# A change to a kernel

A Trainium2 kernel in Tile. Each change is traced through the code before it is run; then its result is given, and at the end why.

## The inputs

From the reference program:

~~~python
kernel_name = 'mk_seq_preln_d1_jaxref_r4_85541d'
_drawn_inputs = setup_inputs
def setup_inputs(seed: int=0):
    np.random.seed(seed)
    _w = jnp.asarray
    def _L0_attn_setup():
        import jax, jax.numpy as jnp
        import numpy as np
        B, T, D, H = (64, 128, 256, 256)
        key = jax.random.key(seed)
        k1, k2, k3 = jax.random.split(key, 3)
        scale = 0.02
        return {'x': jax.random.normal(k1, (B, T, D), dtype=jnp.float32), 'Wi': jax.random.normal(k2, (H, D), dtype=jnp.float32) * scale, 'bi': jnp.zeros((H,), dtype=jnp.float32), 'Wh': jax.random.normal(k3, (H, H), dtype=jnp.float32) * scale, 'bh': jnp.zeros((H,), dtype=jnp.float32)}
    _L0_attn_in = _L0_attn_setup()
    def _L0_ffn_setup():
        import jax, jax.numpy as jnp
        import numpy as np
        B, T, D = (4, 512, 256)
        H, DH, E, SEL = (8, 64, 5, 2)
        def _topk_mask(logits, k):
            _, idx = jax.lax.top_k(logits, k)
            return jnp.sum(jax.nn.one_hot(idx, logits.shape[-1], dtype=logits.dtype), axis=-2)
        key = jax.random.key(seed)
        ks = jax.random.split(key, 7)
        s = 0.02
        x = jax.random.normal(ks[0], (B, T, D), dtype=jnp.float32)
        Wq = jax.random.normal(ks[1], (D, H * DH), dtype=jnp.float32) * s
        Wk = jax.random.normal(ks[2], (D, H * DH), dtype=jnp.float32) * s
        Ws = jax.random.normal(ks[3], (D, H * E), dtype=jnp.float32) * s
        Wd = jax.random.normal(ks[4], (D, H * E), dtype=jnp.float32) * s
        Wv = jax.random.normal(ks[5], (E, D, DH), dtype=jnp.float32) * s
        Wo = jax.random.normal(ks[6], (E, DH, D), dtype=jnp.float32) * s
        return {'x': x, 'Wq': Wq, 'Wk': Wk, 'Ws': Ws, 'Wd': Wd, 'Wv': Wv, 'Wo': Wo}
    _L0_ffn_in = _L0_ffn_setup()
    _d = {'L0_attn_x': _L0_attn_in['x'], 'L0_attn_Wi': _L0_attn_in['Wi'], 'L0_attn_bi': _L0_attn_in['bi'], 'L0_attn_Wh': _L0_attn_in['Wh'], 'L0_attn_bh': _L0_attn_in['bh'], 'L0_ffn_Wq': _L0_ffn_in['Wq'], 'L0_ffn_Wk': _L0_ffn_in['Wk'], 'L0_ffn_Ws': _L0_ffn_in['Ws'], 'L0_ffn_Wd': _L0_ffn_in['Wd'], 'L0_ffn_Wv': _L0_ffn_in['Wv'], 'L0_ffn_Wo': _L0_ffn_in['Wo']}
    _x0 = _d['L0_attn_x']
    _d['L0_attn_x'] = jax.random.normal(jax.random.fold_in(jax.random.key(seed), 1), (2, 2048, 256), dtype=_x0.dtype)
    del _x0
    return _d
def setup_inputs(seed=0):
    import zlib
    import numpy as np
    out = dict(_drawn_inputs(seed))
    spreads = {'L0_attn_bi': (0.0, 0.1), 'L0_attn_bh': (0.0, 0.1)}
    factors = {'L0_ffn_Wq': 8.0,
     'L0_ffn_Wk': 8.0,
     'L0_ffn_Ws': 7.448,
     'L0_ffn_Wd': 5.795,
     'L0_ffn_Wv': 2.752,
     'L0_ffn_Wo': 2.773}
    for name, (base, spread) in spreads.items():
        noise = np.random.default_rng([zlib.crc32(name.encode()), seed]).standard_normal(out[name].shape)
        drawn = base * np.exp(spread * noise) if base else spread * noise
        out[name] = jnp.asarray(drawn.astype(out[name].dtype))
    for name, factor in factors.items():
        out[name] = (out[name] * factor).astype(out[name].dtype)
    return out
~~~

## The kernel

This version passes the check below.

~~~python
from contextlib import ExitStack
import concourse.bass as bass
import concourse.tile as tile
from concourse import mybir
from concourse.masks import make_identity
from concourse._compat import with_exitstack
F32 = mybir.dt.float32
I32 = mybir.dt.int32
AF = mybir.ActivationFunctionType
ALU = mybir.AluOpType
AX = mybir.AxisListType
P = 128
EPS = 1e-5
PSUM = bass.MemoryType.PSUM
@with_exitstack
def rnn_then_switchhead_kernel(
    ctx: ExitStack,
    tc: tile.TileContext,
    x: bass.AP,
    WiT: bass.AP,
    bi: bass.AP,
    WhT: bass.AP,
    bh: bass.AP,
    Wq: bass.AP,
    Wk: bass.AP,
    Ws: bass.AP,
    Wd: bass.AP,
    Wv: bass.AP,
    Wo: bass.AP,
    out: bass.AP,
):
    nc = tc.nc
    B, T, D = x.shape
    E, _, DH = Wv.shape
    H = Wq.shape[1] // DH
    KC = D // P
    NCH = T // P
    NP = H // 2
    QB = 512
    NQ = T // QB
    QS = QB // P
    ED = E * DH
    HE = H * E
    SCALE = float(DH) ** -0.5
    const = ctx.enter_context(tc.tile_pool(name="const", bufs=1))
    keep = ctx.enter_context(tc.tile_pool(name="keep", bufs=1))
    rw = ctx.enter_context(ExitStack())
    rconst = rw.enter_context(tc.tile_pool(name="rconst", bufs=1))
    xt = []
    for c in range(NCH):
        t = rconst.tile([P, B, D], F32, tag=f"x{c}", name=f"x{c}")
        xt.append(t)
    dram = ctx.enter_context(tc.tile_pool(name="dram", bufs=1, space=bass.MemoryType.DRAM))
    x1d = dram.tile([NCH, P, B, D], F32, name="x1d")
    xvd = dram.tile([B, NCH // 4, P, 4, DH, E], F32, name="xvd")
    def load_x(c):
        nc.sync.dma_start(
            out=xt[c], in_=x.rearrange("b (n s) d -> s n b d", s=NCH)[c]
        )
    load_x(0)
    wi = rconst.tile([P, KC, D], F32, name="wi")
    wh = rconst.tile([P, KC, D], F32, name="wh")
    bias = rconst.tile([P, 2, KC], F32, name="bias")
    bsum = rconst.tile([P, KC], F32, name="bsum")
    nc.scalar.dma_start(out=wi, in_=WiT.rearrange("(c p) h -> p c h", p=P))
    nc.scalar.dma_start(out=wh, in_=WhT.rearrange("(c p) h -> p c h", p=P))
    with nc.allow_non_contiguous_dma(reason="two columns of biases"):
        nc.scalar.dma_start(out=bias[:, 0, :], in_=bi.rearrange("(c p) -> p c", p=P))
        nc.scalar.dma_start(out=bias[:, 1, :], in_=bh.rearrange("(c p) -> p c", p=P))
    nc.vector.tensor_tensor(bsum, bias[:, 0, :], bias[:, 1, :], ALU.add)
    ident = const.tile([P, P], F32, name="ident")
    make_identity(nc, ident)
    for c in range(1, NCH):
        load_x(c)
    wsd = const.tile([P, KC, 2 * HE], F32, name="wsd")
    nc.scalar.dma_start(out=wsd[:, :, 0:HE], in_=Ws.rearrange("(c p) g -> p c g", p=P))
    nc.scalar.dma_start(out=wsd[:, :, HE:], in_=Wd.rearrange("(c p) g -> p c g", p=P))
    wq = const.tile([P, KC, H * DH], F32, name="wq")
    wk = const.tile([P, KC, H * DH], F32, name="wk")
    wv = const.tile([P, KC, E, DH], F32, name="wv")
    wo = const.tile([P, (ED + P - 1) // P, D], F32, name="wo")
    nc.sync.dma_start(out=wq, in_=Wq.rearrange("(c p) h -> p c h", p=P))
    nc.sync.dma_start(out=wk, in_=Wk.rearrange("(c p) h -> p c h", p=P))
    for kc in range(KC):
        nc.sync.dma_start(
            out=wv[:, kc], in_=Wv[:, kc * P : (kc + 1) * P, :].rearrange("e p k -> p e k")
        )
    wo_rows = Wo.rearrange("e k d -> (e k) d")
    o_chunks = [(i, min(P, ED - i)) for i in range(0, ED, P)]
    for i, (r0, n) in enumerate(o_chunks):
        nc.sync.dma_start(out=wo[0:n, i, :], in_=wo_rows[r0 : r0 + n, :])
    fold = const.tile([P, DH], F32, name="fold")
    nc.vector.tensor_tensor(fold, ident[:, 0:DH], ident[:, DH:P], ALU.add)
    ones32 = const.tile([P, 32], F32, name="ones32")
    nc.vector.memset(ones32, 1.0)
    lower = const.tile([P, E, E], F32, name="lower")
    nc.vector.memset(lower, 0.0)
    for e in range(1, E):
        nc.vector.memset(lower[:, e, 0:e], 1.0)
    xn2T = keep.tile([P, KC, B, T], F32, name="xn2T")
    gates_all = keep.tile([P, NCH, B, 2 * HE], F32, name="gates_all")
    gates = [gates_all[:, c] for c in range(NCH)]
    def layer_norm(pool, dst, src, nm):
        st = pool.tile([P, B, 6], F32, tag="ln_st", name=f"st{nm}")
        mv = pool.tile([P, B, 2], F32, tag="ln_mv", name=f"mv{nm}")
        for b in range(B):
            nc.vector.bn_stats(st[:, b, :], src[:, b, :])
            nc.vector.bn_aggr(mv[:, b, :], st[:, b, :])
        v = pool.tile([P, B], F32, tag="ln_v", name=f"v{nm}")
        nc.vector.tensor_scalar(v, mv[:, :, 1], EPS, None, ALU.add)
        half = pool.tile([P, B], I32, tag="ln_i", name=f"i{nm}")
        nc.vector.tensor_scalar(half, v.bitcast(I32), 1, None, ALU.logical_shift_right)
        y = pool.tile([P, B], I32, tag="ln_y", name=f"y{nm}")
        nc.vector.tensor_scalar(y, half, -1.0, float(0x5F3759DF), ALU.mult, ALU.add)
        y = y.bitcast(F32)
        for n in range(4):
            a = pool.tile([P, B], F32, tag="ln_a", name=f"a{nm}_{n}")
            nc.vector.scalar_tensor_tensor(a, y, -0.5, y, ALU.mult, ALU.mult)
            h = pool.tile([P, B], F32, tag="ln_h", name=f"h{nm}_{n}")
            nc.vector.tensor_tensor(h, a, v, ALU.mult)
            z = pool.tile([P, B], F32, tag="ln_z", name=f"z{nm}_{n}")
            nc.vector.scalar_tensor_tensor(z, h, 1.5, y, ALU.add, ALU.mult)
            y = z
        for b in range(B):
            nc.vector.tensor_scalar(
                dst[:, b, :],
                src[:, b, :],
                mv[:, b, 0:1],
                y[:, b : b + 1],
                ALU.subtract,
                ALU.mult,
            )
    S = NCH
    NS = P
    rst = rw.enter_context(tc.tile_pool(name="rst", bufs=1))
    xi = rst.tile([P, KC, S, B, NS], F32, name="xi")
    hs = rst.tile([P, KC, S, B, NS], F32, name="hs")
    ends = rst.tile([P, KC, B, NS + 1], F32, name="ends")
    ones = rst.tile([P, 1], F32, name="ones")
    nc.vector.memset(ends, 0.0)
    nc.vector.memset(ones, 1.0)
    with tc.tile_pool(name="prep", bufs=2) as pp, tc.tile_pool(
        name="lna", bufs=3
    ) as lnp, tc.tile_pool(name="ps_xi", bufs=4, space=PSUM) as ps_xi, tc.tile_pool(
        name="ps_t", bufs=2, space=PSUM
    ) as ps_t:
        for c in range(NCH):
            xn = pp.tile([P, B, D], F32, tag="xn", name=f"xn{c}")
            layer_norm(lnp, xn, xt[c], f"a{c}")
            tp = ps_t.tile([P, KC, B, P], F32, tag="tp", name=f"tpa{c}")
            for kc in range(KC):
                for b in range(B):
                    nc.tensor.transpose(
                        tp[:, kc, b, :], xn[:, b, kc * P : (kc + 1) * P], ident
                    )
            xnT = pp.tile([P, KC, B, P], F32, tag="xnT", name=f"xnT{c}")
            nc.vector.tensor_copy(xnT, tp)
            for mc in range(KC):
                px = ps_xi.tile([P, B, P], F32, tag="px", name=f"px{c}_{mc}")
                for kc in range(KC):
                    nc.tensor.matmul(
                        px.rearrange("p b n -> p (b n)"),
                        lhsT=wi[:, kc, mc * P : (mc + 1) * P],
                        rhs=xnT[:, kc].rearrange("p b n -> p (b n)"),
                        start=kc == 0,
                        stop=kc == KC - 1,
                    )
                nc.scalar.activation(
                    xi[:, mc, c], px, AF.Identity, bias=bsum[:, mc : mc + 1]
                )
    TOL = 4 * 2.0**-23
    with tc.tile_pool(name="step", bufs=3) as sp, tc.tile_pool(
        name="ps_h", bufs=1, space=PSUM
    ) as ps_h, tc.tile_pool(name="ps_c", bufs=1, space=PSUM) as ps_c:
        def run(nm, from_zero, keep_states):
            prev = None if from_zero else (lambda kc, b: ends[:, kc, b, 0:NS])
            for s in range(S):
                dst = {}
                if keep_states:
                    h = hs[:, :, s]
                elif s == S - 1:
                    h = ends[:, :, :, 1:]
                else:
                    h = sp.tile([P, KC, B, NS], F32, tag="h", name=f"h{nm}_{s}")
                for b in range(B):
                    if prev is None:
                        for mc in range(KC):
                            nc.scalar.activation(h[:, mc, b, :], xi[:, mc, s, b, :], AF.Tanh)
                        continue
                    ph = [
                        ps_h.tile([P, NS], F32, tag=f"ph{b}_{mc}", name=f"ph{nm}_{s}_{b}_{mc}")
                        for mc in range(KC)
                    ]
                    pre = sp.tile([P, KC, NS], F32, tag=f"pre{b}", name=f"pre{nm}_{s}_{b}")
                    for mc in range(KC):
                        for kc in range(KC):
                            nc.tensor.matmul(
                                ph[mc],
                                lhsT=wh[:, kc, mc * P : (mc + 1) * P],
                                rhs=prev(kc, b),
                                start=kc == 0,
                                stop=kc == KC - 1,
                            )
                        nc.vector.tensor_tensor(
                            pre[:, mc, :], ph[mc], xi[:, mc, s, b, :], ALU.add
                        )
                        nc.scalar.activation(h[:, mc, b, :], pre[:, mc, :], AF.Tanh)
                prev = lambda kc, b, h=h: h[:, kc, b, :]
        run("a", True, False)
        run("b", False, True)
        N = KC * B * NS
        off = sp.tile([P, KC, B, NS], F32, tag="off", bufs=1, name="off")
        nc.vector.tensor_tensor(off, hs[:, :, S - 1], ends[:, :, :, 1:], ALU.subtract)
        good = sp.tile([P, KC, B, NS], F32, tag="good", bufs=1, name="good")
        nc.vector.tensor_scalar(good, off, TOL, None, ALU.is_le)
        nc.vector.scalar_tensor_tensor(good, off, -TOL, good, ALU.is_ge, ALU.mult)
        count = sp.tile([P, 1], F32, tag="count", bufs=1, name="count")
        nc.vector.tensor_reduce(count, good.rearrange("p c b n -> p (c b n)"), AX.X, ALU.add)
        pc = ps_c.tile([1, 1], F32, tag="pc", name="pc")
        nc.tensor.matmul(pc, lhsT=count, rhs=ones, start=True, stop=True)
        again = sp.tile([1, 1], I32, tag="again", bufs=1, name="again")
        nc.vector.tensor_scalar(again, pc, float(P * N) - 0.5, None, ALU.is_lt)
        flag = nc.values_load(again[0:1, 0:1], min_val=0, max_val=1)
        with tc.If(flag > 0):
            with tc.For_i(0, NS - 2, 1):
                nc.vector.tensor_copy(ends[:, :, :, 1:], hs[:, :, S - 1])
                run("c", False, True)
    with tc.tile_pool(name="rnn", bufs=2) as rp, tc.tile_pool(
        name="ln", bufs=3
    ) as lnp, tc.tile_pool(name="ps_tb", bufs=2, space=PSUM) as ps_t, tc.tile_pool(
        name="ps_g", bufs=2, space=PSUM
    ) as ps_g:
        def after(c):
            x1 = xt[c]
            xn = rp.tile([P, B, D], F32, tag="xn2", name=f"xn2_{c}")
            gl = rp.tile([P, B, 2 * HE], F32, tag="gl", name=f"gl{c}")
            def residual():
                tp = ps_t.tile([P, B, KC, P], F32, tag="tp", name=f"tpb{c}")
                for b in range(B):
                    for kc in range(KC):
                        nc.tensor.transpose(
                            tp[:, b, kc, :],
                            hs[:, kc, c, b, :],
                            ident,
                        )
                nc.vector.tensor_tensor(
                    x1, x1, tp.rearrange("p b c d -> p b (c d)"), ALU.add
                )
                nc.sync.dma_start(out=x1d[c], in_=x1)
            def norm():
                layer_norm(lnp, xn, x1, f"b{c}")
            def turn():
                tp = ps_t.tile([P, KC, B, P], F32, tag="tp", name=f"tpc{c}")
                for kc in range(KC):
                    for b in range(B):
                        nc.tensor.transpose(
                            tp[:, kc, b, :], xn[:, b, kc * P : (kc + 1) * P], ident
                        )
                nc.vector.tensor_copy(xn2T[:, :, :, c * P : (c + 1) * P], tp)
            def logits():
                pg = ps_g.tile([P, B, 2 * HE], F32, tag="pg", name=f"pg{c}")
                for b in range(B):
                    for kc in range(KC):
                        nc.tensor.matmul(
                            pg[:, b, :],
                            lhsT=xn2T[:, kc, b, c * P : (c + 1) * P],
                            rhs=wsd[:, kc, :],
                            start=kc == 0,
                            stop=kc == KC - 1,
                        )
                nc.vector.tensor_copy(gl, pg)
            def choose():
                G = B * 2 * H
                g = gl.rearrange("p b (h e) -> p (b h) e", e=E)
                other = g.unsqueeze(2).to_broadcast([P, G, E, E])
                own = g.unsqueeze(3).to_broadcast([P, G, E, E])
                gt = rp.tile([P, G, E, E], F32, tag="gt", bufs=1, name=f"gt{c}")
                eq = rp.tile([P, G, E, E], F32, tag="eq", bufs=1, name=f"eq{c}")
                nc.vector.tensor_tensor(gt, other, own, ALU.is_gt)
                nc.vector.tensor_tensor(eq, other, own, ALU.is_equal)
                eqf = eq.rearrange("p g e f -> p g (e f)")
                nc.vector.tensor_tensor(
                    eqf,
                    eqf,
                    lower.rearrange("p e f -> p (e f)").unsqueeze(1).to_broadcast([P, G, E * E]),
                    ALU.mult,
                )
                nc.vector.tensor_tensor(gt, gt, eq, ALU.add)
                rank = rp.tile([P, G, E], F32, tag="rank", name=f"rank{c}")
                nc.vector.tensor_reduce(rank, gt, AX.X, ALU.add)
                nc.vector.tensor_scalar(
                    gates[c].rearrange("p b (h e) -> p (b h) e", e=E),
                    rank,
                    1.5,
                    None,
                    ALU.is_lt,
                )
                sg = rp.tile([P, B, HE], F32, tag="sg", name=f"sg{c}")
                nc.scalar.activation(sg, gl[:, :, 0:HE], AF.Sigmoid)
                nc.vector.tensor_tensor(
                    gates[c][:, :, 0:HE], gates[c][:, :, 0:HE], sg, ALU.mult
                )
            return [residual, norm, turn, logits, choose]
        for c in range(NCH):
            for f in after(c):
                f()
    rw.close()
    U_T = NCH // 4
    LAG = U_T + 2
    RING = 2 * (LAG + 1) + 2
    big = ctx.enter_context(tc.tile_pool(name="big", bufs=1))
    ap = ctx.enter_context(tc.tile_pool(name="attn", bufs=2))
    ps_s = ctx.enter_context(tc.tile_pool(name="ps_s", bufs=2, space=PSUM))
    ps_o = ctx.enter_context(tc.tile_pool(name="ps_o", bufs=1, space=PSUM))
    ps_m = ctx.enter_context(tc.tile_pool(name="ps_m", bufs=2, space=PSUM))
    def misc(shape, nm):
        return ps_m.tile(shape, F32, tag="m", name=nm)
    heads = [(b, h) for b in range(B) for h in range(H)]
    units = [(i, n) for i in range(len(heads)) for n in range(NQ)]
    NT = len(units) * U_T
    k_of, v_of, q_of, xq_of, y_of = {}, {}, {}, {}, {}
    ring, m_of, mm_of, mx_of, top_of, o_of, den_of = {}, {}, {}, {}, {}, {}, {}
    HC = NCH // 2
    def keys(i, part):
        b, h = heads[i]
        if part == 0:
            k_of[i] = ap.tile([P, HC, P], F32, tag="k", name=f"k{i}")
        pk = misc([P, HC // 2, P], f"pk{i}_{part}")
        c0 = part * HC
        xc = xn2T[:, :, b, :].rearrange("p k (c o n) -> p k c o n", o=2, n=P)
        for kc in range(KC):
            for o in range(2):
                nc.tensor.matmul(
                    pk[o * DH : (o + 1) * DH],
                    lhsT=wk[:, kc, h * DH : (h + 1) * DH],
                    rhs=xc[:, kc, c0 // 2 : (c0 + HC) // 2, o, :],
                    start=kc == 0,
                    stop=kc == KC - 1,
                )
        nc.scalar.copy(k_of[i][:, c0 // 2 : (c0 + HC) // 2, :], pk)
    def queries(i, part):
        b, h = heads[i]
        pq = misc([P, QB], f"pq{i}_{part}")
        for kc in range(KC):
            for o in range(2):
                n = 2 * part + o
                nc.tensor.matmul(
                    pq[o * DH : (o + 1) * DH, :],
                    lhsT=wq[:, kc, h * DH : (h + 1) * DH],
                    rhs=xn2T[:, kc, b, n * QB : (n + 1) * QB],
                    start=kc == 0,
                    stop=kc == KC - 1,
                )
        q = ap.tile([P, QB], F32, tag="q", name=f"q{i}_{part}")
        qs = ap.tile([P, QB], F32, tag="qs", name=f"qs{i}_{part}")
        nc.scalar.mul(q, pq, SCALE)
        nc.sync.dma_start(out=qs[0:DH, :], in_=q[DH:P, :])
        nc.sync.dma_start(out=qs[DH:P, :], in_=q[0:DH, :])
        q_of[i, 2 * part] = (q, qs)
        q_of[i, 2 * part + 1] = (qs, q)
    def experts(b, c):
        if c % 4 == 0:
            xq_of["x", b] = ap.tile([P, 4, DH, E], F32, tag="xw", bufs=1, name=f"xw{b}_{c}")
        pv = misc([P, E, DH], f"pv{b}_{c}")
        for kc in range(KC):
            nc.tensor.matmul(
                pv.rearrange("p e k -> p (e k)"),
                lhsT=xn2T[:, kc, b, c * P : (c + 1) * P],
                rhs=wv[:, kc].rearrange("p e k -> p (e k)"),
                start=kc == 0,
                stop=kc == KC - 1,
            )
        nc.scalar.copy(xq_of["x", b][:, c % 4], pv.rearrange("p e k -> p k e"))
        if c % 4 == 3:
            nc.sync.dma_start(out=xvd[b, c // 4], in_=xq_of["x", b])
    def fetch(i, part):
        xq = ap.tile([P, 4, DH, E], F32, tag="xq", bufs=1, name=f"xq{i}_{part}")
        nc.sync.dma_start(out=xq, in_=xvd[heads[i][0], part])
        xq_of[i, part] = xq
    def mix(i, part):
        b, h = heads[i]
        if part == 0:
            v_of[i] = ap.tile([P, NCH, DH], F32, tag="v", name=f"v{i}")
        w = gates_all[:, 4 * part : 4 * part + 4, b, h * E : (h + 1) * E]
        pr = ap.tile([P, 4, DH, E], F32, tag="pr", bufs=1, name=f"pr{i}_{part}")
        nc.vector.tensor_tensor(
            pr, xq_of.pop((i, part)), w.unsqueeze(2).to_broadcast([P, 4, DH, E]), ALU.mult
        )
        xq_of["p", i, part] = pr
    def mix_sum(i, part):
        pr = xq_of.pop(("p", i, part))
        nc.vector.tensor_reduce(v_of[i][:, 4 * part : 4 * part + 4, :], pr, AX.X, ALU.add)
    def scores(t):
        i, n = units[t // HC]
        c = t % HC
        ss = ps_s.tile([P, 2, QB], F32, tag="s", name=f"s{t}")
        for o in range(2):
            half = slice(o * DH, (o + 1) * DH)
            nc.tensor.matmul(
                ss[:, o, :],
                lhsT=k_of[i][half, c, :],
                rhs=q_of[i, n][o][half, :],
                start=True,
                stop=True,
            )
        return ss
    def stage(t, ss):
        p = ap.tile([P, 2, QB], F32, tag="p", bufs=RING, name=f"p{t}")
        nc.scalar.copy(p, ss)
        ring[t] = p
    def largest(t, ss):
        u, c = t // HC, t % HC
        if c == 0:
            return
        if c == 1:
            m_of[u] = ap.tile([P, 2, QB], F32, tag="mx", bufs=1, name=f"m{u}")
        nc.vector.tensor_tensor(m_of[u], ss, ring[t - 1] if c == 1 else m_of[u], ALU.max)
        if c == HC - 1:
            mm_of[u] = ap.tile([P, QB], F32, tag="mm", bufs=1, name=f"mm{u}")
            m = m_of.pop(u)
            nc.vector.tensor_tensor(mm_of[u], m[:, 0, :], m[:, 1, :], ALU.max)
    def turn_max(u):
        pm = misc([P, QS, P], f"pm{u}")
        mm = mm_of.pop(u)
        for s in range(QS):
            nc.tensor.transpose(pm[:, s, :], mm[:, s * P : (s + 1) * P], ident)
        mx_of[u] = (pm, ap.tile([P, QS], F32, tag="mq", name=f"mq{u}"))
    def reduce_max(u):
        pm, mq = mx_of[u]
        nc.vector.tensor_reduce(mq, pm, AX.X, ALU.max)
    def spread_max(u):
        _, mq = mx_of.pop(u)
        pt = misc([P, QS, P], f"pt{u}")
        for s in range(QS):
            nc.tensor.transpose(pt[:, s, :], mq[:, s : s + 1].to_broadcast([P, P]), ident)
        top_of[u] = ap.tile([P, QB], F32, tag="top", name=f"top{u}")
        nc.scalar.copy(top_of[u], pt.rearrange("p s q -> p (s q)"))
    def subtract(t):
        u, c = t // HC, t % HC
        p = ring[t]
        nc.gpsimd.tensor_tensor(
            p, p, top_of[u].unsqueeze(1).to_broadcast([P, 2, QB]), ALU.subtract
        )
    def exponential(t):
        nc.scalar.activation(ring[t], ring[t], AF.Exp)
    def products(t):
        u, c = t // HC, t % HC
        i, _ = units[u]
        if c == 0:
            o_of[u] = ps_o.tile([P, QB], F32, tag="o", name=f"o{u}")
        for o in range(2):
            nc.tensor.matmul(
                o_of[u][o * DH : (o + 1) * DH, :],
                lhsT=v_of[i][:, 2 * c + o, :],
                rhs=ring[t][:, o, :],
                start=c == 0,
                stop=c == HC - 1,
            )
    def sums(t):
        u, c = t // HC, t % HC
        if c == 0:
            den_of[u] = ps_o.tile([P, QB], F32, tag="d", name=f"d{u}")
        for g in range(4):
            nc.tensor.matmul(
                den_of[u][32 * g : 32 * (g + 1), :],
                lhsT=ones32,
                rhs=ring[t + g // 2][:, g % 2, :],
                start=c == 0,
                stop=c == HC - 2,
                tile_position=(0, 32 * g),
            )
        ring.pop(t)
        ring.pop(t + 1)
    def take(u):
        os = ap.tile([P, QB], F32, tag="os", bufs=1, name=f"os{u}")
        nc.scalar.copy(os, o_of.pop(u))
        o_of["s", u] = os
    def take_sums(u):
        ds = ap.tile([P, QB], F32, tag="ds", bufs=1, name=f"ds{u}")
        nc.scalar.copy(ds, den_of.pop(u))
        den_of["s", u] = ds
    def close(u):
        i, n = units[u]
        b, h = heads[i]
        os, ds = o_of.pop(("s", u)), den_of.pop(("s", u))
        pd = misc([P, QS, P], f"pd{u}")
        for s in range(QS):
            nc.tensor.transpose(pd[:, s, :], ds[:, s * P : (s + 1) * P], ident)
        po = misc([P, QS, DH], f"po{u}")
        for s in range(QS):
            nc.tensor.matmul(
                po[:, s, :], lhsT=os[:, s * P : (s + 1) * P], rhs=fold, start=True, stop=True
            )
        den = ap.tile([P, QS], F32, tag="den", name=f"den{u}")
        nc.vector.tensor_reduce(
            den, pd.rearrange("p s (g r) -> p s g r", r=32)[:, :, :, 0], AX.X, ALU.add
        )
        rec = ap.tile([P, QS], F32, tag="rec", name=f"rec{u}")
        nc.vector.reciprocal(rec, den)
        mask = gates_all[:, n * QS : (n + 1) * QS, b, HE + h * E : HE + (h + 1) * E]
        mr = ap.tile([P, QS, E], F32, tag="mr", name=f"mr{u}")
        nc.vector.tensor_tensor(
            mr, mask, rec.unsqueeze(2).to_broadcast([P, QS, E]), ALU.mult
        )
        if h == 0:
            y_of[b, n] = ap.tile([P, QS, E, DH], F32, tag="y", bufs=NQ, name=f"y{b}_{n}")
        y = y_of[b, n]
        pr = y if h == 0 else ap.tile([P, QS, E, DH], F32, tag="pro", bufs=1, name=f"pro{u}")
        nc.vector.tensor_tensor(
            pr,
            po.unsqueeze(2).to_broadcast([P, QS, E, DH]),
            mr.unsqueeze(3).to_broadcast([P, QS, E, DH]),
            ALU.mult,
        )
        o_of["p", u] = (y, pr)
    def gather(u):
        y, pr = o_of.pop(("p", u))
        if y is not pr:
            nc.vector.tensor_tensor(y, y, pr, ALU.add)
    yT_of = {}
    def turn_out(b, c):
        yf = y_of[b, c // QS][:, c % QS].rearrange("p e k -> p (e k)")
        py = misc([P, len(o_chunks), P], f"py{b}_{c}")
        for k, (r0, m) in enumerate(o_chunks):
            nc.tensor.transpose(py[0:m, k, :], yf[:, r0 : r0 + m], ident)
        yT = ap.tile([P, len(o_chunks), P], F32, tag="yT", bufs=1, name=f"yT{b}_{c}")
        full = sum(m == P for _, m in o_chunks)
        nc.scalar.copy(yT[:, 0:full, :], py[:, 0:full, :])
        for k, (r0, m) in enumerate(o_chunks):
            if m < P:
                nc.scalar.copy(yT[0:m, k, :], py[0:m, k, :])
        z = ap.tile([P, D], F32, tag="z", name=f"z{b}_{c}")
        nc.sync.dma_start(out=z, in_=x1d[c, :, b, :])
        yT_of[b, c] = (yT, z)
    def project_out(b, c):
        yT, z = yT_of.pop((b, c))
        pz = misc([P, D], f"pz{b}_{c}")
        for k, (r0, m) in enumerate(o_chunks):
            nc.tensor.matmul(
                pz,
                lhsT=yT[0:m, k, :],
                rhs=wo[0:m, k, :],
                start=k == 0,
                stop=k == len(o_chunks) - 1,
            )
        nc.vector.tensor_tensor(z, pz, z, ALU.add)
        nc.sync.dma_start(out=out[b].rearrange("(n s) d -> s n d", s=NCH)[c], in_=z)
    before, behind = {}, {}
    def at(table, T, f, *a):
        table.setdefault(T, []).append(lambda: f(*a))
    H_T = NQ * U_T
    for i, (b, h) in enumerate(heads):
        T0 = i * H_T
        if i > 0:
            at(before, T0 - 2 * U_T + 1, keys, i, 0)
            at(before, T0 - 2 * U_T + 3, queries, i, 0)
            at(before, T0 - U_T + 1, keys, i, 1)
        at(before, T0 + 1, queries, i, 1)
        for part in range(4):
            T = T0 + U_T * (part - 3) if i > 0 else T0 + part
            at(behind if i > 0 else before, T - 1 if i > 0 else T, fetch, i, part)
            at(behind, T, mix, i, part)
            at(before, T + 1, mix_sum, i, part)
        if h == H - 3 and b + 1 < B:
            for c in range(NCH):
                at(behind, T0 + c, experts, b + 1, c)
    for u, (i, n) in enumerate(units):
        b, h = heads[i]
        T1 = (u + 1) * U_T
        at(before, T1, turn_max, u)
        at(before, T1, reduce_max, u)
        at(behind, T1, spread_max, u)
        at(behind, T1 + LAG, close, u)
        at(before, T1 + LAG + 1, gather, u)
        if h == H - 1:
            for s in range(QS):
                at(behind, T1 + LAG + 1 + s, turn_out, b, n * QS + s)
                at(before, T1 + LAG + 2 + s, project_out, b, n * QS + s)
    with tc.manual_schedule():
        keys(0, 0)
        queries(0, 0)
        keys(0, 1)
        for c in range(NCH):
            experts(0, c)
        for T in range(NT + LAG + U_T + 4):
            new = [t for t in (2 * T, 2 * T + 1) if T < NT]
            sub = [t for t in (2 * (T - LAG + 1), 2 * (T - LAG + 1) + 1) if 0 <= t < 2 * NT]
            old = [t for t in (2 * (T - LAG), 2 * (T - LAG) + 1) if 0 <= t < 2 * NT]
            u_old = (T - LAG) // U_T - 1
            done = (T - LAG) % U_T == 0 and 0 <= u_old < len(units)
            if done:
                take(u_old)
            if old:
                exponential(old[1])
            for t in new:
                ss = scores(t)
                stage(t, ss)
                largest(t, ss)
            if done:
                take_sums(u_old)
            for t in sub:
                subtract(t)
            for f in before.pop(T, []):
                f()
            for t in old:
                products(t)
            if old:
                sums(old[0])
            if sub:
                exponential(sub[0])
            for f in behind.pop(T, []):
                f()
        assert not before and not behind
def kernel(
    L0_attn_x,
    L0_attn_Wi,
    L0_attn_bi,
    L0_attn_Wh,
    L0_attn_bh,
    L0_ffn_Wq,
    L0_ffn_Wk,
    L0_ffn_Ws,
    L0_ffn_Wd,
    L0_ffn_Wv,
    L0_ffn_Wo,
):
    import numpy as np
    import concourse.bacc as bacc
    from concourse.bass_utils import run_bass_kernel_spmd
    ins = {
        "x": L0_attn_x,
        "WiT": np.asarray(L0_attn_Wi).T,
        "bi": L0_attn_bi,
        "WhT": np.asarray(L0_attn_Wh).T,
        "bh": L0_attn_bh,
        "Wq": L0_ffn_Wq,
        "Wk": L0_ffn_Wk,
        "Ws": L0_ffn_Ws,
        "Wd": L0_ffn_Wd,
        "Wv": L0_ffn_Wv,
        "Wo": L0_ffn_Wo,
    }
    nc = bacc.Bacc("TRN2", target_bir_lowering=False, num_devices=1)
    arrays, args = {}, []
    for name, a in ins.items():
        a = np.ascontiguousarray(a)
        arrays[f"in_{name}"] = a
        args.append(
            nc.dram_tensor(f"in_{name}", a.shape, mybir.dt.from_np(a.dtype), kind="ExternalInput").ap()
        )
    o = nc.dram_tensor("out_0", tuple(L0_attn_x.shape), F32, kind="ExternalOutput").ap()
    with tile.TileContext(nc) as tc:
        rnn_then_switchhead_kernel(tc, *args, o)
    r = run_bass_kernel_spmd(nc, [arrays], core_ids=[0])
    return r.results[0]["out_0"]
~~~

## The check

Each version is built for the chip and then run in the instruction-level simulator with its race detector on. The run must end, and the outputs must be finite and agree with the reference within bounds. A version can fail by a data race, a semaphore race, a deadlock, NaN or inf, wrong values, a read of memory that it has not written, or a refusal by the build. The simulator fills memory that was never written with NaN and refuses most reads of bytes that still belong to an earlier tile. Tile gives a tile its slot at its first write; tiles of one tag take their slots in the order in which the code first writes them, while other ready work may be reordered; a deadlock over slots is found when the kernel is built. The race detector takes semaphore waits and drains, with what follows from them, as order. Queue order serves between TensorE's matmuls and transposes, except in the row-tile case below; on another engine it does not order a compute instruction's write after an earlier compute instruction's read, whatever the distance. It also counts as data races, when nothing orders them, two engines on one PSUM bank and 32-partition quadrant, reads included; two matmuls from different row tiles of one tiling mode into one bank and quadrant; and two Pool instructions in which different Q7 cores both read or both write the same 16 partitions, the cores being counted from each operand's start partition. A wait on an engine's compute instruction covers its earlier compute instructions. Most reads of SBUF or PSUM bytes last written under another tensor's name are refused, padding included.

## Change 1, to the kernel above

~~~diff
--- before.py
+++ after.py
@@ -93,43 +93,58 @@
     nc.vector.tensor_tensor(fold, ident[:, 0:DH], ident[:, DH:P], ALU.add)
     ones32 = const.tile([P, 32], F32, name="ones32")
     nc.vector.memset(ones32, 1.0)
-    lower = const.tile([P, E, E], F32, name="lower")
-    nc.vector.memset(lower, 0.0)
-    for e in range(1, E):
-        nc.vector.memset(lower[:, e, 0:e], 1.0)
+    ramp = const.tile([P, E], F32, name="ramp")
+    for e in range(E):
+        nc.vector.memset(ramp[:, e : e + 1], float(e))
     xn2T = keep.tile([P, KC, B, T], F32, name="xn2T")
     gates_all = keep.tile([P, NCH, B, 2 * HE], F32, name="gates_all")
-    gates = [gates_all[:, c] for c in range(NCH)]
-    def layer_norm(pool, dst, src, nm):
-        st = pool.tile([P, B, 6], F32, tag="ln_st", name=f"st{nm}")
-        mv = pool.tile([P, B, 2], F32, tag="ln_mv", name=f"mv{nm}")
-        for b in range(B):
-            nc.vector.bn_stats(st[:, b, :], src[:, b, :])
-            nc.vector.bn_aggr(mv[:, b, :], st[:, b, :])
-        v = pool.tile([P, B], F32, tag="ln_v", name=f"v{nm}")
+    def stats(pool, mv, src, nm):
+        st = pool.tile([P, 6], F32, tag="ln_st", name=f"st{nm}")
+        nc.vector.bn_stats(st, src)
+        nc.vector.bn_aggr(mv, st)
+    def scales(pool, mv, n, nm):
+        neg = pool.tile([P, n], F32, tag=f"ln_m{n}", name=f"m{nm}")
+        nc.vector.tensor_scalar(neg, mv[:, :, 0], -1.0, None, ALU.mult)
+        v = pool.tile([P, n], F32, tag=f"ln_v{n}", name=f"v{nm}")
         nc.vector.tensor_scalar(v, mv[:, :, 1], EPS, None, ALU.add)
-        half = pool.tile([P, B], I32, tag="ln_i", name=f"i{nm}")
+        half = pool.tile([P, n], I32, tag=f"ln_i{n}", name=f"i{nm}")
         nc.vector.tensor_scalar(half, v.bitcast(I32), 1, None, ALU.logical_shift_right)
-        y = pool.tile([P, B], I32, tag="ln_y", name=f"y{nm}")
+        y = pool.tile([P, n], I32, tag=f"ln_y{n}", name=f"y{nm}")
         nc.vector.tensor_scalar(y, half, -1.0, float(0x5F3759DF), ALU.mult, ALU.add)
         y = y.bitcast(F32)
-        for n in range(4):
-            a = pool.tile([P, B], F32, tag="ln_a", name=f"a{nm}_{n}")
+        for k in range(4):
+            a = pool.tile([P, n], F32, tag=f"ln_a{n}", name=f"a{nm}_{k}")
             nc.vector.scalar_tensor_tensor(a, y, -0.5, y, ALU.mult, ALU.mult)
-            h = pool.tile([P, B], F32, tag="ln_h", name=f"h{nm}_{n}")
+            h = pool.tile([P, n], F32, tag=f"ln_h{n}", name=f"h{nm}_{k}")
             nc.vector.tensor_tensor(h, a, v, ALU.mult)
-            z = pool.tile([P, B], F32, tag="ln_z", name=f"z{nm}_{n}")
+            z = pool.tile([P, n], F32, tag=f"ln_z{n}", name=f"z{nm}_{k}")
             nc.vector.scalar_tensor_tensor(z, h, 1.5, y, ALU.add, ALU.mult)
             y = z
-        for b in range(B):
-            nc.vector.tensor_scalar(
-                dst[:, b, :],
-                src[:, b, :],
-                mv[:, b, 0:1],
-                y[:, b : b + 1],
-                ALU.subtract,
-                ALU.mult,
-            )
+        return neg, y
+    def normalize(dst, src, neg, y, k):
+        nc.gpsimd.tensor_scalar(
+            dst, src, neg[:, k : k + 1], y[:, k : k + 1], ALU.add, ALU.mult
+        )
+    def choose(pool, gl, b, c0, n, nm):
+        g = gl.rearrange("p c (h e) -> p (c h) e", e=E)
+        G = n * 2 * H
+        rank = pool.tile([P, n, 2 * HE], F32, tag=f"rank{n}", bufs=1, name=f"rank{nm}")
+        r = rank.rearrange("p c (h e) -> p (c h) e", e=E)
+        nc.vector.tensor_copy(r, ramp.unsqueeze(1).to_broadcast([P, G, E]))
+        for d in range(1, E):
+            a = pool.tile([P, G, E - d], F32, tag=f"later{n}", bufs=2 if n > 4 else 1, name=f"lt{nm}_{d}")
+            nc.vector.tensor_tensor(a, g[:, :, d:E], g[:, :, 0 : E - d], ALU.is_gt)
+            nc.gpsimd.tensor_tensor(r[:, :, 0 : E - d], r[:, :, 0 : E - d], a, ALU.add)
+            nc.gpsimd.tensor_tensor(r[:, :, d:E], r[:, :, d:E], a, ALU.subtract)
+        sg = pool.tile([P, n, HE], F32, tag=f"sg{n}", bufs=1, name=f"sg{nm}")
+        nc.scalar.activation(sg, gl[:, :, 0:HE], AF.Exp, scale=-1.0)
+        nc.vector.tensor_scalar(sg, sg, 1.0, None, ALU.add)
+        nc.vector.reciprocal(sg, sg)
+        ga = gates_all[:, c0 : c0 + n, b, :]
+        nc.vector.tensor_scalar(ga[:, :, HE:], rank[:, :, HE:], 1.5, None, ALU.is_lt)
+        nc.vector.scalar_tensor_tensor(
+            ga[:, :, 0:HE], rank[:, :, 0:HE], 1.5, sg, ALU.is_lt, ALU.mult
+        )
     S = NCH
     NS = P
     rst = rw.enter_context(tc.tile_pool(name="rst", bufs=1))
@@ -139,35 +154,44 @@
     ones = rst.tile([P, 1], F32, name="ones")
     nc.vector.memset(ends, 0.0)
     nc.vector.memset(ones, 1.0)
-    with tc.tile_pool(name="prep", bufs=2) as pp, tc.tile_pool(
+    with tc.tile_pool(name="prep", bufs=3) as pp, tc.tile_pool(
         name="lna", bufs=3
     ) as lnp, tc.tile_pool(name="ps_xi", bufs=4, space=PSUM) as ps_xi, tc.tile_pool(
-        name="ps_t", bufs=2, space=PSUM
+        name="ps_t", bufs=3, space=PSUM
     ) as ps_t:
-        for c in range(NCH):
-            xn = pp.tile([P, B, D], F32, tag="xn", name=f"xn{c}")
-            layer_norm(lnp, xn, xt[c], f"a{c}")
-            tp = ps_t.tile([P, KC, B, P], F32, tag="tp", name=f"tpa{c}")
-            for kc in range(KC):
+        c0 = 0
+        for n in (1, 1, 2, 4, 4, 4):
+            mv = pp.tile([P, n * B, 2], F32, tag=f"mv{n}", name=f"mva{c0}")
+            for c in range(c0, c0 + n):
                 for b in range(B):
-                    nc.tensor.transpose(
-                        tp[:, kc, b, :], xn[:, b, kc * P : (kc + 1) * P], ident
+                    stats(lnp, mv[:, (c - c0) * B + b, :], xt[c][:, b, :], f"a{c}_{b}")
+            neg, y = scales(lnp, mv, n * B, f"a{c0}")
+            for c in range(c0, c0 + n):
+                xn = pp.tile([P, B, D], F32, tag="xn", name=f"xn{c}")
+                for b in range(B):
+                    normalize(xn[:, b, :], xt[c][:, b, :], neg, y, (c - c0) * B + b)
+                tp = ps_t.tile([P, KC, B, P], F32, tag="tp", name=f"tpa{c}")
+                for kc in range(KC):
+                    for b in range(B):
+                        nc.tensor.transpose(
+                            tp[:, kc, b, :], xn[:, b, kc * P : (kc + 1) * P], ident
+                        )
+                xnT = pp.tile([P, KC, B, P], F32, tag="xnT", name=f"xnT{c}")
+                nc.scalar.copy(xnT, tp)
+                for mc in range(KC):
+                    px = ps_xi.tile([P, B, P], F32, tag="px", name=f"px{c}_{mc}")
+                    for kc in range(KC):
+                        nc.tensor.matmul(
+                            px.rearrange("p b n -> p (b n)"),
+                            lhsT=wi[:, kc, mc * P : (mc + 1) * P],
+                            rhs=xnT[:, kc].rearrange("p b n -> p (b n)"),
+                            start=kc == 0,
+                            stop=kc == KC - 1,
+                        )
+                    nc.scalar.activation(
+                        xi[:, mc, c], px, AF.Identity, bias=bsum[:, mc : mc + 1]
                     )
-            xnT = pp.tile([P, KC, B, P], F32, tag="xnT", name=f"xnT{c}")
-            nc.vector.tensor_copy(xnT, tp)
-            for mc in range(KC):
-                px = ps_xi.tile([P, B, P], F32, tag="px", name=f"px{c}_{mc}")
-                for kc in range(KC):
-                    nc.tensor.matmul(
-                        px.rearrange("p b n -> p (b n)"),
-                        lhsT=wi[:, kc, mc * P : (mc + 1) * P],
-                        rhs=xnT[:, kc].rearrange("p b n -> p (b n)"),
-                        start=kc == 0,
-                        stop=kc == KC - 1,
-                    )
-                nc.scalar.activation(
-                    xi[:, mc, c], px, AF.Identity, bias=bsum[:, mc : mc + 1]
-                )
+            c0 += n
     TOL = 4 * 2.0**-23
     with tc.tile_pool(name="step", bufs=3) as sp, tc.tile_pool(
         name="ps_h", bufs=1, space=PSUM
@@ -226,84 +250,53 @@
                 nc.vector.tensor_copy(ends[:, :, :, 1:], hs[:, :, S - 1])
                 run("c", False, True)
     with tc.tile_pool(name="rnn", bufs=2) as rp, tc.tile_pool(
-        name="ln", bufs=3
-    ) as lnp, tc.tile_pool(name="ps_tb", bufs=2, space=PSUM) as ps_t, tc.tile_pool(
-        name="ps_g", bufs=2, space=PSUM
-    ) as ps_g:
-        def after(c):
-            x1 = xt[c]
-            xn = rp.tile([P, B, D], F32, tag="xn2", name=f"xn2_{c}")
-            gl = rp.tile([P, B, 2 * HE], F32, tag="gl", name=f"gl{c}")
-            def residual():
+        name="ln", bufs=2
+    ) as lnp, tc.tile_pool(name="ps_tb", bufs=3, space=PSUM) as ps_t, tc.tile_pool(
+        name="ps_tc", bufs=2, space=PSUM
+    ) as ps_c, tc.tile_pool(name="ps_g", bufs=2, space=PSUM) as ps_g:
+        GC = NCH // 2
+        for g in range(2):
+            mv = rp.tile([P, GC, 2], F32, tag="mv", name=f"mvb{g}")
+            for k in range(GC):
+                c = g * GC + k
                 tp = ps_t.tile([P, B, KC, P], F32, tag="tp", name=f"tpb{c}")
                 for b in range(B):
                     for kc in range(KC):
+                        nc.tensor.transpose(tp[:, b, kc, :], hs[:, kc, c, b, :], ident)
+                nc.vector.tensor_tensor(
+                    xt[c], xt[c], tp.rearrange("p b c d -> p b (c d)"), ALU.add
+                )
+                nc.sync.dma_start(out=x1d[c], in_=xt[c])
+                stats(lnp, mv[:, k, :], xt[c][:, 0, :], f"b{c}")
+            neg, y = scales(lnp, mv, GC, f"b{g}")
+            gl = rp.tile([P, GC, 2 * HE], F32, tag="gl", name=f"gl{g}")
+            for k in range(0, GC, 2):
+                c = g * GC + k
+                xn = rp.tile([P, 2, D], F32, tag="xn2", name=f"xn2_{c}")
+                tp = ps_c.tile([P, KC, 2, P], F32, tag="tc", name=f"tpc{c}")
+                for o in range(2):
+                    normalize(xn[:, o, :], xt[c + o][:, 0, :], neg, y, k + o)
+                    for kc in range(KC):
                         nc.tensor.transpose(
-                            tp[:, b, kc, :],
-                            hs[:, kc, c, b, :],
-                            ident,
+                            tp[:, kc, o, :], xn[:, o, kc * P : (kc + 1) * P], ident
                         )
-                nc.vector.tensor_tensor(
-                    x1, x1, tp.rearrange("p b c d -> p b (c d)"), ALU.add
+                nc.scalar.copy(
+                    xn2T[:, :, 0, c * P : (c + 2) * P], tp.rearrange("p k o n -> p k (o n)")
                 )
-                nc.sync.dma_start(out=x1d[c], in_=x1)
-            def norm():
-                layer_norm(lnp, xn, x1, f"b{c}")
-            def turn():
-                tp = ps_t.tile([P, KC, B, P], F32, tag="tp", name=f"tpc{c}")
-                for kc in range(KC):
-                    for b in range(B):
-                        nc.tensor.transpose(
-                            tp[:, kc, b, :], xn[:, b, kc * P : (kc + 1) * P], ident
-                        )
-                nc.vector.tensor_copy(xn2T[:, :, :, c * P : (c + 1) * P], tp)
-            def logits():
-                pg = ps_g.tile([P, B, 2 * HE], F32, tag="pg", name=f"pg{c}")
-                for b in range(B):
+                if k % 4 == 0:
+                    pg = ps_g.tile([P, 4, 2 * HE], F32, tag="pg", name=f"pg{c}")
+                for o in range(2):
                     for kc in range(KC):
                         nc.tensor.matmul(
-                            pg[:, b, :],
-                            lhsT=xn2T[:, kc, b, c * P : (c + 1) * P],
+                            pg[:, k % 4 + o, :],
+                            lhsT=xn2T[:, kc, 0, (c + o) * P : (c + o + 1) * P],
                             rhs=wsd[:, kc, :],
                             start=kc == 0,
                             stop=kc == KC - 1,
                         )
-                nc.vector.tensor_copy(gl, pg)
-            def choose():
-                G = B * 2 * H
-                g = gl.rearrange("p b (h e) -> p (b h) e", e=E)
-                other = g.unsqueeze(2).to_broadcast([P, G, E, E])
-                own = g.unsqueeze(3).to_broadcast([P, G, E, E])
-                gt = rp.tile([P, G, E, E], F32, tag="gt", bufs=1, name=f"gt{c}")
-                eq = rp.tile([P, G, E, E], F32, tag="eq", bufs=1, name=f"eq{c}")
-                nc.vector.tensor_tensor(gt, other, own, ALU.is_gt)
-                nc.vector.tensor_tensor(eq, other, own, ALU.is_equal)
-                eqf = eq.rearrange("p g e f -> p g (e f)")
-                nc.vector.tensor_tensor(
-                    eqf,
-                    eqf,
-                    lower.rearrange("p e f -> p (e f)").unsqueeze(1).to_broadcast([P, G, E * E]),
-                    ALU.mult,
-                )
-                nc.vector.tensor_tensor(gt, gt, eq, ALU.add)
-                rank = rp.tile([P, G, E], F32, tag="rank", name=f"rank{c}")
-                nc.vector.tensor_reduce(rank, gt, AX.X, ALU.add)
-                nc.vector.tensor_scalar(
-                    gates[c].rearrange("p b (h e) -> p (b h) e", e=E),
-                    rank,
-                    1.5,
-                    None,
-                    ALU.is_lt,
-                )
-                sg = rp.tile([P, B, HE], F32, tag="sg", name=f"sg{c}")
-                nc.scalar.activation(sg, gl[:, :, 0:HE], AF.Sigmoid)
-                nc.vector.tensor_tensor(
-                    gates[c][:, :, 0:HE], gates[c][:, :, 0:HE], sg, ALU.mult
-                )
-            return [residual, norm, turn, logits, choose]
-        for c in range(NCH):
-            for f in after(c):
-                f()
+                if k % 4 == 2:
+                    nc.scalar.copy(gl[:, k - 2 : k + 2, :], pg)
+            choose(rp, gl, 0, g * GC, GC, f"b{g}")
     rw.close()
     U_T = NCH // 4
     LAG = U_T + 2
@@ -359,8 +352,6 @@
         q_of[i, 2 * part] = (q, qs)
         q_of[i, 2 * part + 1] = (qs, q)
     def experts(b, c):
-        if c % 4 == 0:
-            xq_of["x", b] = ap.tile([P, 4, DH, E], F32, tag="xw", bufs=1, name=f"xw{b}_{c}")
         pv = misc([P, E, DH], f"pv{b}_{c}")
         for kc in range(KC):
             nc.tensor.matmul(
@@ -370,9 +361,9 @@
                 start=kc == 0,
                 stop=kc == KC - 1,
             )
-        nc.scalar.copy(xq_of["x", b][:, c % 4], pv.rearrange("p e k -> p k e"))
-        if c % 4 == 3:
-            nc.sync.dma_start(out=xvd[b, c // 4], in_=xq_of["x", b])
+        xw = ap.tile([P, DH, E], F32, tag="xw", name=f"xw{b}_{c}")
+        nc.scalar.copy(xw, pv.rearrange("p e k -> p k e"))
+        nc.sync.dma_start(out=xvd[b, c // 4, :, c % 4], in_=xw)
     def fetch(i, part):
         xq = ap.tile([P, 4, DH, E], F32, tag="xq", bufs=1, name=f"xq{i}_{part}")
         nc.sync.dma_start(out=xq, in_=xvd[heads[i][0], part])
@@ -545,6 +536,38 @@
             )
         nc.vector.tensor_tensor(z, pz, z, ALU.add)
         nc.sync.dma_start(out=out[b].rearrange("(n s) d -> s n d", s=NCH)[c], in_=z)
+    late = {}
+    def load_late(b, c):
+        late["x", c] = ap.tile([P, D], F32, tag="xl", name=f"xl{b}_{c}_{len(late)}")
+        nc.sync.dma_start(out=late["x", c], in_=x1d[c, :, b, :])
+    def stats_late(b, c):
+        if c == 0:
+            late["mv"] = ap.tile([P, NCH, 2], F32, tag="mvl", bufs=1, name=f"mvl{b}")
+        stats(ap, late["mv"][:, c, :], late["x", c], f"l{b}_{c}")
+    def scales_late(b):
+        late["s"] = scales(ap, late["mv"], NCH, f"l{b}")
+    def normalize_late(b, c):
+        normalize(late["x", c], late["x", c], *late["s"], c)
+    def turn_late(b, c):
+        tp = misc([P, KC, P], f"tpl{b}_{c}")
+        for kc in range(KC):
+            nc.tensor.transpose(tp[:, kc, :], late["x", c][:, kc * P : (kc + 1) * P], ident)
+        nc.scalar.copy(xn2T[:, :, b, c * P : (c + 1) * P], tp)
+    def logits_late(b, c):
+        if c % 4 == 0:
+            late["g"] = ap.tile([P, 4, 2 * HE], F32, tag="gll", bufs=1, name=f"gll{b}_{c}")
+        pg = misc([P, 2 * HE], f"pgl{b}_{c}")
+        for kc in range(KC):
+            nc.tensor.matmul(
+                pg,
+                lhsT=xn2T[:, kc, b, c * P : (c + 1) * P],
+                rhs=wsd[:, kc, :],
+                start=kc == 0,
+                stop=kc == KC - 1,
+            )
+        nc.scalar.copy(late["g"][:, c % 4, :], pg)
+    def choose_late(b, c):
+        choose(ap, late["g"], b, c, 4, f"l{b}_{c}")
     before, behind = {}, {}
     def at(table, T, f, *a):
         table.setdefault(T, []).append(lambda: f(*a))
@@ -557,13 +580,36 @@
             at(before, T0 - U_T + 1, keys, i, 1)
         at(before, T0 + 1, queries, i, 1)
         for part in range(4):
-            T = T0 + U_T * (part - 3) if i > 0 else T0 + part
-            at(behind if i > 0 else before, T - 1 if i > 0 else T, fetch, i, part)
-            at(behind, T, mix, i, part)
-            at(before, T + 1, mix_sum, i, part)
+            if i == 0:
+                at(behind, part, fetch, i, part)
+                at(before, part + 1, mix, i, part)
+                at(before, part + 1, mix_sum, i, part)
+            else:
+                T = T0 + U_T * (part - 3)
+                at(behind, T - 1, fetch, i, part)
+                at(behind, T, mix, i, part)
+                at(before, T + 1, mix_sum, i, part)
+        if i == 0:
+            for c in range(NCH):
+                at(before, c // 4, experts, b, c)
         if h == H - 3 and b + 1 < B:
             for c in range(NCH):
                 at(behind, T0 + c, experts, b + 1, c)
+    for b in range(1, B):
+        T0 = (b - 1) * H * H_T + LAG
+        for c in range(NCH):
+            at(behind, T0 + c, load_late, b, c)
+            at(behind, T0 + c + 1, stats_late, b, c)
+        T0 += NCH + 2
+        at(behind, T0, scales_late, b)
+        for c in range(NCH):
+            T = T0 + 2 * c
+            at(behind, T, load_late, b, c)
+            at(behind, T + 1, normalize_late, b, c)
+            at(behind, T + 2, turn_late, b, c)
+            at(before, T + 4, logits_late, b, c)
+            if c % 4 == 3:
+                at(behind, T + 4, choose_late, b, c - 3)
     for u, (i, n) in enumerate(units):
         b, h = heads[i]
         T1 = (u + 1) * U_T
@@ -580,8 +626,6 @@
         keys(0, 0)
         queries(0, 0)
         keys(0, 1)
-        for c in range(NCH):
-            experts(0, c)
         for T in range(NT + LAG + U_T + 4):
             new = [t for t in (2 * T, 2 * T + 1) if T < NT]
             sub = [t for t in (2 * (T - LAG + 1), 2 * (T - LAG + 1) + 1) if 0 <= t < 2 * NT]
~~~

### Trace

1. Inventory, in diff order.
- `lower` is replaced by `ramp`, `[P, E]` in `const`.
- `layer_norm` is split into `stats`, `scales` (tags `ln_*{n}`) and `normalize` on Pool. `choose` moves up, with tags `rank{n}`, `later{n}`, `sg{n}`.
- The prep loop runs in groups 1, 1, 2, 4, 4, 4; `ps_t` goes to 3 bufs.
- The block after the RNN normalizes batch 0 only, with pools `ps_tb` 3, `ps_tc` 2, `ps_g` 2.
- `experts` uses a one-chunk `xw` with two bufs.
- New `*_late` functions handle batch 1, with tags `xl`, `mvl`, `gll`.
- The tables change: for head 0, `fetch` goes to `behind` at `part`, `mix` to `before` at `part + 1`, and `experts(0, c)` to `before` at `c // 4`.

2. `choose` ranks. For i < j = i+d, `a` is 1 when g[j] > g[i]. The rank of j starts at j and loses `a`; the rank of i gains `a`. A tie leaves the lower index first, as `top_k` does. `1.5, None, ALU.is_lt` then keeps two. The sigmoid is Exp with `scale=-1.0`, plus 1, reciprocal. The values agree.

3. `scales` and `normalize`. `neg` is minus the mean, and `(src + neg) * y` equals the old form. Prep column `(c - c0) * B + b` is the one that `stats` filled. Pool touches only SBUF here, each core on its own 16 partitions. Can `y` lose its slot? It is the last `z`; a later group's `z` that would take its slot must wait until the Pool readers release it, and those need only PE and ACT work. No cycle is formed.

4. PSUM. Prep: 4 `px` + 3 `tp` = 7 banks. After the RNN: 3 + 2 + 2 = 7. Attention: `ps_s` 4, `ps_o` 2, `ps_m` 2 = 8, as before; the late `misc` tiles are 1 KiB and 320 B. Four groups share one `pg` bank. Each runs start to stop before the next on TensorE, and the Trainium skill's PSUM page says `first_mm` clears bits, not data. Finished columns survive, and the copy comes at `k % 4 == 2`.

5. SBUF in attention, in bytes.
- `const`: 512+640+4096+4096+2560+3072+256+128+32 = 15392. `keep`: 32768+10240 = 43008.
- `attn`, old tags: `p` 65536, `q`/`qs` 8192, `k` 8192, `xw` 2560, `xq` 5120, `v` 8192, `pr` 5120, `mx` 4096, `mm` 2048, `mq` 64, `top` 4096, `os`+`ds` 4096, `den`+`rec` 128, `mr` 192, `y` 20480, `pro` 5120, `yT` 1536, `z` 2048 = 146816.
- New: `xl` 2048, `mvl` 128, `ln_st` 64, seven `ln_*16` tags 896, `gll` 1280, `rank4` 1280, `later4` 1024, `sg4` 640 = 7360.
- Total 212576 against about 208 KiB. It fits by some 200 to 300 bytes, counting only printed tiles.

6. Late timeline, with U_T = 4, H_T = 16, LAG = 6. First pass: load c at 6+c, stats at 7+c. At T = 7 the list holds stats 0, then load 1. The last stats is at 22, and scales at 24. Second pass: load at 24+2c, normalize at 25+2c, turn at 26+2c (appended before load c+1), logits in `before` at 28+2c. The last choose is at 58. Batch 1 is first needed by `experts(1, 0)` at 80, `mix(8, 0)` at 116 and `keys(8, 0)` at 121. `gll` with one buf is read by choose at 34, and rewritten from 36. This timeline is sound.

7. `x1d[c]` is stored with both batches after the residual addition, so `load_late` reads written bytes. Each `xvd[0, part]` gets its four stores in `before` at T = part, ahead of `fetch(0, part)` in `behind`. `mix_sum(0, 3)` falls at T = 4, and `products(0)` at T = 6. Values and order on these buffers hold.

8. Is the one-buffer `xq` tag still taken and released in turn at the seam between heads 0 and 1? Head 0: `fetch(0, 0)` behind 0, `mix(0, 0)` before 1, `fetch(0, 1)` behind 1, `mix(0, 1)` before 2. Those alternate. Last trip: `fetch(0, 3)` is behind 3 and `mix(0, 3)` is before 4. Head 1, part 0: T = 16 + 4·(0−3) = 4, and `at(behind, T - 1, fetch, i, part)` puts `fetch(1, 0)` behind 3 too, appended after `fetch(0, 3)`. The emitted order is therefore `fetch(0, 3)`, `fetch(1, 0)`, `mix(0, 3)`. Two `xq` tiles are wanted at once, with `bufs=1`.

9. Following that: in the old tables, `mix(0, 3)` stood in `behind` at 3 ahead of `fetch(1, 0)`, so the release came first. Now the first write of `xq1_0` needs the slot of `xq0_3`, whose only reader is emitted later. All of this lies inside `with tc.manual_schedule():`. If order is kept as one sequence, the slot is never freed and the build finds a deadlock. If order is kept per engine, SP stalls at `fetch(1, 0)` while Vector reaches `mix(0, 3)`. That needs only `fetch(0, 3)` and earlier work, and `largest` at T = 4 needs no later SP transfer, so it would resolve. The body of `manual_schedule` is not printed.

10. Are there other slot inversions? `pr`: `mix` is followed at once by `mix_sum` for head 0, and `mix(1, 0)` is behind 4, after `mix_sum(0, 3)`. `later4`: both Pool readers come before the next Vector write. `xw` with two bufs and `xl` with two bufs alternate. `p`: 14 live of 16. Among the tags checked, the head 0 to head 1 seam is the single inversion.

11. Weighing. Arithmetic, PSUM, space and late timing close. The place found above where the written order asks for a slot before its release is `fetch(1, 0)` ahead of `mix(0, 3)`. Under an explicitly manual order, a slot deadlock at build is the likeliest first failure. A pass remains well possible if engines advance independently. The thin space margin is a lesser risk.

Verdict before the run: it deadlocks (chance of passing: 42 in 100).

### Result

The version passed the check. It also gave the right result on a Trainium2 chip.

## Why change 1 passed

A near version deadlocked:

~~~text
DeadlockException: Deadlock detected!
Tile xq0_3_2487 (needed by I-2488, InstDMACopy from kernel.py::369) is waiting for a slot of tag 'xq' of pool 'attn' (bufs=1); all of that tag's slots are held by xq1_0_2473.
Tile s12_2526 (needed by I-2527, InstMatmult from kernel.py::390) is waiting for a slot of tag 's' of pool 'ps_s' (bufs=2); all of that tag's slots are held by s10_2509, s11_2515.
If the tiles on a line above must be live at the same time, raise bufs= for their tag or give some of them another tag.
  line 696, in kernel: with tile.TileContext(nc) as tc:
~~~

From that version to this one:

~~~diff
--- before.py
+++ after.py
@@ -582,7 +582,7 @@
         for part in range(4):
             if i == 0:
-                at(before, part + 1, fetch, i, part)
-                at(behind, part + 1, mix, i, part)
-                at(behind, part + 1, mix_sum, i, part)
+                at(behind, part, fetch, i, part)
+                at(before, part + 1, mix, i, part)
+                at(before, part + 1, mix_sum, i, part)
             else:
                 T = T0 + U_T * (part - 3)
~~~

The tight place is the one-buffer `xq` tag where head 0 meets head 1. `at(behind, T - 1, fetch, i, part)` gives T = 16 + 4·(0−3) = 4, so `fetch(1, 0)` stands in `behind` 3.

In the near version `fetch(0, 3)` stood in `before` 4, after it. `xq1_0` therefore took the slot, and the message shows `xq0_3` waiting on it. The slot's reader is `mix(1, 0)` in `behind` 4, queued on Vector after `mix(0, 3)`, which needs `xq0_3`. That closes the cycle. The second line, `s12` waiting on `s10` and `s11`, is likely its consequence: their `largest` calls queue on Vector behind the stuck mix.

Now `at(behind, part, fetch, i, part)` puts `fetch(0, 3)` in `behind` 3, and head 0 is appended before head 1. `xq0_3` takes the slot first. `fetch(1, 0)` then waits for `mix(0, 3)`, moved to `before` 4, which needs nothing from a later SP transfer.

The deciding rule comes from the check's text and the code: slots go in written order of first writes, so a later tile may wait, provided the release it waits for does not depend on that later tile or on work queued behind its first write.

The trace in hindsight. Step 9 left two branches open, and step 11 went wrong by favouring the first. "If order is kept as one sequence, the slot is never freed" treats a waiting first write as holding back every engine. The order found in step 8 is correct, but `fetch(1, 0)` only stalls SP. Step 9's own second branch was right: `mix(0, 3)` needs `fetch(0, 3)`, already issued, and nothing later from SP. The opening page's statement in the Trainium skill that engines are unsynchronized, and `nc.vector.tensor_tensor` against `nc.sync.dma_start` in the two functions, supported that branch before the run.

The near message agrees. `xq0_3` is requested at T = 4, yet PE had moved on to ask for `s12`, which belongs to T = 6, so one blocked tile did not stop the others.

In the kernel before the change the seam was closed because `mix(0, 3)` preceded `fetch(1, 0)` in `behind` 3. Step 5's sum of 212576 bytes recounts correctly. No second fault was named.

To carry over. When a reschedule makes two tiles of a one-buffer tag meet, check which is first written first, then follow the holder's reader on its own engine: it is a deadlock only if that reader needs, or sits behind something that needs, the waiting tile or work queued behind its first write.
